# A change to a kernel

A Trainium2 kernel in Tile for eight cores. Each change is traced through the code before it is run; then its result is given, and at the end why.

## The inputs

From the reference program:

~~~python
kernel_name = 'mk_hybrid_d1_jaxref_r4_a27b57'
~~~

The reference program's inputs, by name, type and shape, before any split over the cores:

~~~text
L0_attn_a_x: bfloat16 [8, 512, 256]
L0_attn_a_Wq: bfloat16 [256, 256]
L0_attn_a_Wkv: bfloat16 [256, 256]
L0_attn_a_Wo: bfloat16 [256, 256]
L0_attn_a_bo: bfloat16 [256]
L0_attn_a_Wo0: bfloat16 [256, 256]
L0_attn_a_bo0: bfloat16 [256]
L0_attn_b_Wr: bfloat16 [256, 256]
L0_attn_b_Wk: bfloat16 [256, 256]
L0_attn_b_Wv: bfloat16 [256, 256]
L0_attn_b_Wg: bfloat16 [256, 256]
L0_attn_b_Wt: bfloat16 [256, 256]
L0_attn_b_Wa: bfloat16 [256, 256]
L0_attn_b_Wb: bfloat16 [256, 256]
L0_attn_b_Wo: bfloat16 [256, 256]
L0_attn_b_conv_w: bfloat16 [256, 1, 4]
L0_attn_b_base_decay: bfloat16 [256]
L0_attn_b_ln_weight: bfloat16 [256]
L0_ffn_w_up: bfloat16 [1024, 256]
L0_ffn_w_down: bfloat16 [256, 1024]
~~~

## The kernel

This version passes the check below. Parts that the changes do not touch are left out, as marked.

~~~python
import numpy as np
import ml_dtypes
import concourse.bass as bass
from concourse import mybir
from concourse.kernels.custom_comms.mesh import tile_mesh_allgather_device
A = mybir.AluOpType
F = mybir.ActivationFunctionType
X = mybir.AxisListType.X
f32 = mybir.dt.float32
# ... lines 10 to 16 stand in the diff
    a = ap.unsqueeze(axis)
    shape = list(a.shape)
    shape[axis] = n
    return a.to_broadcast(shape)
def _consts():
    p = np.arange(128)
    same = (p[:, None] // 16 == p[None, :] // 16).astype(np.float32)
    ident = np.eye(128, dtype=np.float32)
    ext = np.zeros((128, 16, 128), np.float32)
    for i in range(16):
        ext[:, i, :] = same * (p[None, :] % 16 == i)
# ... lines 28 to 41 left out
    first = b16(np.concatenate([ident, irep, masks.reshape(128, -1)], 1))
    late = b16(np.concatenate([-same, same / 16, ident * ehi, ident * (eps - ehi), np.ones((128, 128)), ext.reshape(128, -1)], 1))
    rot = np.concatenate([np.cos(fr), np.sin(fr), hm], 1).astype(np.float32)
    return first, late, rot
def kernel(tc, ins, outs):
    nc = tc.nc
    W = {k.replace("L0_", ""): v[:] for k, v in ins.items()}
    out = outs[0]
    first_np, late_np, rot_np = _consts()
    first_d = nc.inline_tensor(first_np, name="c_first")
# ... lines 52 to 57 stand in the diff
        early = ExitStack()
        ep = early.enter_context(tc.sbuf_pool(name="ep", bufs=1))
        xr = ep.tile([128, 4, 256], bf, name="xr")
        nc.sync.dma_start(out=xr[:], in_=W["attn_a_x"][0].rearrange("(a p) d -> p a d", p=128))
        wq = ep.tile([128, 2, 2, 256], bf, name="wq")
        nc.sync.dma_start(out=wq[:, 1], in_=W["attn_a_Wkv"].rearrange("(a p) d -> p a d", p=128))
        nc.sync.dma_start(out=wq[:, 0], in_=W["attn_a_Wq"].rearrange("(a p) d -> p a d", p=128))
        cf = cp.tile([128, first_np.shape[1]], bf, name="cf")
        nc.sync.dma_start(out=cf[:], in_=first_d[:, :])
        rot = ep.tile([128, rot_np.shape[1]], f32, name="rot")
        nc.sync.dma_start(out=rot[:], in_=rot_d[:, :])
        cl = cp.tile([128, late_np.shape[1]], bf, name="cl")
        tu = ep.tile([128, 2, 1024], bf, name="tu")
        td = ep.tile([128, 8, 256], bf, name="td")
        wbT = cp.tile([128, 8, 2, 256], bf, name="wbT")
# ... lines 73 to 75 left out
        for j, nm in enumerate(("Wb", "Wa", "Wv", "Wk", "Wt", "Wr", "Wg", "Wo")):
            nc.sync.dma_start_transpose(out=wbT[:, j], in_=W["attn_b_" + nm])
        wo = ep.tile([128, 2, 2, 256], bf, name="wo")
        for j, nm in enumerate(("attn_a_Wo0", "attn_a_Wo")):
# ... lines 80 to 89 left out
        lnw = cp.tile([128, 256], bf, name="lnw")
        nc.gpsimd.dma_start(out=lnw[:], in_=W["attn_b_ln_weight"].unsqueeze(0).to_broadcast([128, 256]))
        ident = cf[:, 0:128]
        irep = cf[0:64, 128:256]
        masks = cf[0:64, 256:1280].rearrange("p (m k) -> p m k", m=2)
        nblk, blk16, eI, eI2, ones = (cl[:, k * 128:(k + 1) * 128] for k in range(5))
        ext = cl[:, 640:640 + 2048].rearrange("p (i m) -> p i m", i=16)
# ... lines 97 to 101 left out
        def transposes(ps_pool, dst, srcs, eng):
# ... lines 103 to 106 left out
            src = pt[:, 0:n * 128]
            if len(dst.shape) == 3:
                src = src.rearrange("p (a b) -> p a b", a=dst.shape[1])
            if eng == "v":
                nc.vector.tensor_copy(out=dst, in_=src)
            else:
                nc.scalar.copy(out=dst, in_=src)
        def stats(xin):
            mv = sm.tile([128, 4, 2], f32, name="mv")
            st = sm.tile([128, 4, 6], f32, name="st")
            for t in range(4):
                nc.vector.bn_stats(out=st[:, t], in_=xin[:, t])
                nc.vector.bn_aggr(out=mv[:, t], in_=st[:, t])
            return mv
        def normalize(pool, xin, mv, r, nm):
            xn = pool.tile([128, 4, 256], bf, name=nm)
            for t in range(4):
                nc.vector.tensor_scalar(out=xn[:, t], in0=xin[:, t], scalar1=mv[:, t, 0:1], scalar2=r[:, t:t + 1], op0=A.subtract, op1=A.mult)
            return xn
        def to_T(pool, ps_pool, xn, nm):
            xT = pool.tile([128, 2, 512], bf, name=nm)
            for a in range(2):
                transposes(ps_pool, xT[:, a], [xn[:, t, a * 128:(a + 1) * 128] for t in range(4)], "v" if a else "s")
            return xT
# ... lines 131 to 136 stand in the diff
            ap = es.enter_context(tc.sbuf_pool(name="ap", bufs=1))
            aw = es.enter_context(tc.sbuf_pool(name="aw", bufs=3))
            ps = es.enter_context(tc.psum_pool(name="ps", bufs=2))
            pss = es.enter_context(tc.psum_pool(name="pss", bufs=4))
            pso = es.enter_context(tc.psum_pool(name="pso", bufs=2))
            mv = stats(xr)
            r = sm.tile([128, 4], f32, name="lnr")
            nc.scalar.activation(out=r[:], in_=mv[:, :, 1], func=F.Sqrt, bias=EPS5)
            nc.vector.reciprocal(out=r[:], in_=r[:])
            xn = normalize(ap, xr, mv, r, "xna")
            xT = to_T(ap, ps, xn, "xTa")
# ... lines 148 to 150 left out
            nc.vector.tensor_scalar(out=rv[:, :, 0], in0=wv[:, :, 1], scalar1=-1.0, scalar2=None, op0=A.mult)
            nc.vector.tensor_copy(out=rv[:, :, 1], in_=wv[:, :, 0])
            qk = []
            for m in (1, 0):
                dst = ap.tile([128, 2, 512], bf, name=f"qk{m}")
                for g in range(2):
                    tt = []
                    for wsrc, tab in ((wq, cos), (wrot, sin)):
                        p_ = pss.tile([128, 512], f32, name="s_ps")
                        for a in range(2):
                            nc.tensor.matmul(p_[:], wsrc[:, m, a, g * 128:(g + 1) * 128], xT[:, a], start=(a == 0), stop=(a == 1))
                        t_ = aw.tile([128, 512], f32, name="rt")
# ... lines 163 to 168 left out
            for g in range(2):
                for h in range(8):
                    src = qT[:, g].rearrange("p (s q) -> p s q", s=8)
# ... lines 172 to 177 left out
            for nm, src, dst_ in (("u", tu, wuT), ("d", td, wdT)):
                fl, dst = src[:].rearrange("p a b -> p (a b)"), dst_[:].rearrange("p a b -> p (a b)")
                ac = ap.tile([128, 1], f32, name="ac" + nm)
                nc.scalar.activation(out=dst, in_=fl, func=F.Abs, accum_out=ac[:])
                p_ = pss.tile([128, 512], f32, name="s_ps")
# ... lines 183 to 220 left out
                    P = aw.tile([128, 4, 128], bf, name="P")
# ... lines 222 to 243 left out
        def ffn(xin, xout, tag):
            with ExitStack() as es:
                fp = es.enter_context(tc.sbuf_pool(name="fp" + tag, bufs=1))
                fw = es.enter_context(tc.sbuf_pool(name="fw" + tag, bufs=3))
                ps = es.enter_context(tc.psum_pool(name="fps" + tag, bufs=2))
                pso = es.enter_context(tc.psum_pool(name="fpo" + tag, bufs=1))
                mv = stats(xin)
                l = sm.tile([128, 4], f32, name="lnl")
                nc.scalar.activation(out=l[:], in_=mv[:, :, 1], func=F.Sqrt)
                vr = sm.tile([128, 4], f32, name="vr")
                nc.scalar.activation(out=vr[:], in_=mv[:, :, 1], func=F.Sqrt, bias=EPS5)
                r = sm.tile([128, 4], f32, name="ffr")
                nc.vector.scalar_tensor_tensor(out=r[:], in0=vr[:], scalar=1e-8, in1=l[:], op0=A.mult, op1=A.add)
                nc.vector.reciprocal(out=r[:], in_=r[:])
                xn = normalize(fp, xin, mv, r, "xnf")
                xT = to_T(fp, ps, xn, "xTf")
                hT = fp.tile([128, 8, 512], bf, name="hT")
                ssq = pso.tile([128, 4], f32, name="ssq")
                for f in range(8):
                    p_ = ps.tile([128, 512], f32, name="pp")
                    for a in range(2):
                        nc.tensor.matmul(p_[:], wuT[:, a, f * 128:(f + 1) * 128], xT[:, a], start=(a == 0), stop=(a == 1))
                    nc.scalar.activation(out=hT[:, f], in_=p_[:], func=F.Gelu)
                    h2 = fw.tile([128, 512], bf, name="h2")
                    nc.vector.tensor_tensor(out=h2[:], in0=hT[:, f], in1=hT[:, f], op=A.mult)
                    for t in range(4):
                        nc.tensor.matmul(ssq[:, t:t + 1], h2[:, t * 128:(t + 1) * 128], ones[:, 0:1], start=(f == 0 and t == 0), stop=(f == 7 and t == 3), skip_group_check=True)
                sc = sm.tile([128, 4], f32, name="fsc")
                nc.scalar.activation(out=sc[:], in_=ssq[:], func=F.Sqrt, scale=1.0 / 1024)
                nc.vector.tensor_scalar(out=sc[:], in0=sc[:], scalar1=1e-8, scalar2=None, op0=A.add)
                nc.vector.reciprocal(out=sc[:], in_=sc[:])
                for t in range(4):
                    p_ = ps.tile([128, 512], f32, name="pp")
                    for f in range(8):
                        nc.tensor.matmul(p_[:, 0:256], hT[:, f, t * 128:(t + 1) * 128], wdT[:, f], start=(f == 0), stop=(f == 7))
                    nc.vector.scalar_tensor_tensor(out=xout[:, t], in0=p_[:, 0:256], scalar=sc[:, t:t + 1], in1=xin[:, t], op0=A.mult, op1=A.add)
        ffn(x1, x2, "1")
        early.close()
        L, WU, S = 58, 48, 8
        T = L + WU
        CHUNKS = (0, 10, 22, 34, 46, 58)
        NFILL = 1
        C = 2 * S
        with ExitStack() as es:
            bp = es.enter_context(tc.sbuf_pool(name="bp", bufs=1))
            KK = bp.tile([128, L, 9, 2], bf, name="KK")
            BB = bp.tile([128, L, 9, 2], bf, name="BB")
            rT = bp.tile([128, 2, 512], bf, name="rT")
            gT = bp.tile([128, 2, 512], bf, name="gT")
            kL = bp.tile([128, L, 9, 2], bf, name="kL")
            vL = bp.tile([128, L, 9, 2], bf, name="vL")
            wL = bp.tile([128, L, 9, 2], bf, name="wL")
            KV = bp.tile([128, 16, L, 18], bf, name="KV")
            WR = bp.tile([128, 16, L, 18], bf, name="WR")
            xg = bp.tile([128, 4, 256], f32, name="xg")
            kd = nc.dram_tensor("kd", [2, 128, L, 18], bf)
            for t_ in (kL, vL, wL):
                nc.gpsimd.memset(t_[:, WU:L, 8, :], 0.0)
            with ExitStack() as e2:
                pp = e2.enter_context(tc.sbuf_pool(name="pp", bufs=1))
                pw = e2.enter_context(tc.sbuf_pool(name="pw", bufs=2))
                ps = e2.enter_context(tc.psum_pool(name="bps", bufs=2))
                mv = stats(x2)
                r = sm.tile([128, 4], f32, name="bR")
                nc.scalar.activation(out=r[:], in_=mv[:, :, 1], func=F.Sqrt, bias=EPS5)
                nc.vector.reciprocal(out=r[:], in_=r[:])
                xn = normalize(pp, x2, mv, r, "xnb")
                xT = pp.tile([128, 2, 515], bf, name="xTb")
                nc.vector.memset(xT[:, :, 0:3], 0.0)
                for a in range(2):
                    transposes(ps, xT[:, a, 3:515], [xn[:, t, a * 128:(a + 1) * 128] for t in range(4)], "v" if a else "s")
                def proj(j, g):
                    p_ = ps.tile([128, 512], f32, name="pp")
                    for a in range(2):
                        nc.tensor.matmul(p_[:], wbT[:, j, a, g * 128:(g + 1) * 128], xT[:, a, 3:515], start=(a == 0), stop=(a == 1))
                    return p_
                def perm(ap_, dst, g):
                    nt = 8 * L
                    yield ap_[:, 0:nt].rearrange("p (s l) -> p l s", l=L), dst[:, :, 0:8, g], lambda o: o[:, 0:nt].rearrange("p (s l) -> p l s", l=L)
                    yield ap_[:, nt:512], dst[:, 0:512 - nt, 8, g], lambda o: o[:, nt:512]
                ebd = pp.tile([128, 2], f32, name="ebd")
                nc.scalar.activation(out=ebd[:], in_=bd[:], func=F.Exp, scale=-1.0)
                for g in range(2):
                    p_ = proj(4, g)
# ... lines 328 to 334 left out
                    p_ = proj(3, g)
                    for src, dst, _ in perm(p_[:], kL, g):
                        nc.scalar.copy(out=dst, in_=src)
                    p_ = proj(2, g)
# ... lines 339 to 342 left out
                for lo, hi in zip(CHUNKS, CHUNKS[1:]):
                    for k, t_ in enumerate((KV, WR)):
                        for h in range(8):
                            src = bcast(kd[k, h * 16:(h + 1) * 16, lo:hi].rearrange("i l c -> i (l c)"), 16, 0)
                            (nc.sync if h % 2 else nc.sync).dma_start(out=t_[h * 16:(h + 1) * 16, :, lo:hi].rearrange("p i l c -> p i (l c)"), in_=src)
                for g in range(2):
                    p_ = proj(0, g)
# ... lines 350 to 354 left out
                    for src, dst, v_ in perm(p2[:], BB, g):
                        nc.vector.tensor_tensor(out=dst, in0=src, in1=v_(kf[:]), op=A.mult)
                    for j, dst in ((5, rT), (6, gT)):
                        p_ = proj(j, g)
                        th = pw.tile([128, 512], f32, name="th")
                        nc.scalar.activation(out=th[:], in_=p_[:], func=F.Tanh, scale=0.5)
                        nc.gpsimd.tensor_scalar(out=dst[:, g], in0=th[:], scalar1=0.5, scalar2=0.5, op0=A.mult, op1=A.add)
                dg = pp.tile([128, 2, 4, 128], bf, name="dg")
                cs = pp.tile([128, 2, 4], f32, name="cs")
                nc.vector.tensor_scalar(out=cs[:], in0=cw[:], scalar1=0.1, scalar2=None, op0=A.mult)
                for a in range(2):
                    for k in range(4):
                        nc.gpsimd.tensor_scalar(out=dg[:, a, k], in0=ident, scalar1=cs[:, a, k:k + 1], scalar2=None, op0=A.mult)
                for t in range(4):
                    p_ = ps.tile([128, 512], f32, name="pp")
                    for a in range(2):
                        for k in range(4):
                            nc.tensor.matmul(p_[:, a * 128:(a + 1) * 128], xT[:, a, t * 128 + k:t * 128 + k + 128], dg[:, a, k], start=(k == 0), stop=(k == 3))
# ... lines 373 to 621 stand in the diff
            (nc.sync, nc.scalar)[b % 2].dma_start(out=out[b].rearrange("(a p) d -> p a d", p=128), in_=every[:, b].rearrange("p (a d) -> p a d", a=4))
~~~

## The check

Each version is built for the chip and then run in the instruction-level simulator with its race detector on. The run must end, and the outputs must be finite and agree with the reference within bounds. A version can fail by a data race, a semaphore race, a deadlock, NaN or inf, wrong values, a read of memory that it has not written, or a refusal by the build. The simulator fills memory that was never written with NaN and refuses most reads of bytes that still belong to an earlier tile. Tile gives a tile its slot at its first write; tiles of one tag take their slots in the order in which the code first writes them, while other ready work may be reordered; a deadlock over slots is found when the kernel is built.

## Change 1, to the kernel above

~~~diff
--- before.py
+++ after.py
@@ -10,7 +10,8 @@
 bf = mybir.dt.bfloat16
 u16 = mybir.dt.uint16
 NEG = -1.0e30
-HTOL2, HMAX = 0.25e10, 573.0
+HTOL, HMAX = 0.5e5, 573.0
+GROUPS = (0, 16, 30, 42, 50, 54)
 def input_shard_spec():
     return {"L0_attn_a_x": (("core_a", "core_b", "hbm"), None, None)}
 def bcast(ap, n, axis):
@@ -52,6 +53,7 @@
     late_d = nc.inline_tensor(late_np, name="c_late")
     rot_d = nc.inline_tensor(rot_np, name="c_rot")
     from contextlib import ExitStack
+    from types import SimpleNamespace
     with ExitStack() as top:
         cp = top.enter_context(tc.sbuf_pool(name="cp", bufs=1))
         sm = top.enter_context(tc.sbuf_pool(name="sm", bufs=2))
@@ -131,6 +133,7 @@
         x1 = ep.tile([128, 4, 256], f32, name="x1")
         x2 = cp.tile([128, 4, 256], f32, name="x2")
         x3 = cp.tile([128, 4, 256], f32, name="x3")
+        mine = cp.tile([128, 4, 256], bf, name="mine")
         wuT = cp.tile([128, 2, 1024], bf, name="wuT")
         wdT = cp.tile([128, 8, 256], bf, name="wdT")
         with ExitStack() as es:
@@ -373,249 +376,271 @@
                     nc.vector.tensor_tensor(out=xg[:, t], in0=p_[:, 0:256], in1=xn[:, t], op=A.add)
                     nc.gpsimd.tensor_tensor(out=xg[:, t], in0=xg[:, t], in1=x2[:, t], op=A.add)
             oT = bp.tile([128, 2, 512], bf, name="oTb")
+            keep = bp.tile([128, 6, 16, C], bf, name="keep")
+            env = SimpleNamespace()
+            E_ = mybir.EngineType
+            ENGINES = {E_.PE, E_.DVE, E_.Activation, E_.Pool}
+            def scan_pools(es_, tag, first):
+                env.hp = es_.enter_context(tc.sbuf_pool(name="hp" + tag, bufs=1))
+                env.hr = es_.enter_context(tc.sbuf_pool(name="hr" + tag, bufs=2))
+                env.sw = es_.enter_context(tc.sbuf_pool(name="sw" + tag, bufs=3))
+                pp_ = es_.enter_context(tc.psum_pool(name="sp" + tag, bufs=1))
+                if first:
+                    env.H0 = env.hp.tile([128, 2, WU, 16, 8], bf, name="H0")
+                env.warm = pp_.tile([128, 512], f32, name="warm")
+                env.Pt = [pp_.tile([128, 16, 8], f32, name=f"P{x}") for x in range(2)]
+                env.Ut = [pp_.tile([128, 16, 8], f32, name=f"U{x}") for x in range(2)]
+                env.Qt = [pp_.tile([128, 2, 16, 8], f32, name=f"Q{x}") for x in range(2)]
+                env.xt = pp_.tile([128, 2, 256], f32, name="xt")
+            def kv_unit(ch, i, n=1):
+                lo, hi = CHUNKS[ch:ch + 2]
+                v = KV[:, i:i + n, lo:hi].rearrange("p i l c -> p i (l c)")
+                nc.vector.tensor_tensor(out=v, in0=v, in1=bcast(vL[:, lo:hi].rearrange("p l s g -> p (l s g)"), n, 1), op=A.mult)
+            def col(tile_, x, tau):
+                q, l = divmod(tau, L)
+                return tile_[:, :, l, 2 * q + 8 * x:2 * q + 8 * x + 8]
+            def colb(tile_, x, tau):
+                q, l = divmod(tau, L)
+                return bcast(tile_[:, l].rearrange("p s g -> p (s g)")[:, 2 * q + 8 * x:2 * q + 8 * x + 8], 16, 1)
+            def extract(Hu, Hd, n, parts):
+                for k, H in enumerate((Hu, Hd)):
+                    for i in range(16):
+                        yield "pe"
+                        rhs = H(i)
+                        o_ = env.xt[:, k, 0:n]
+                        if len(rhs.shape) == 4:
+                            o_ = o_.rearrange("p (a l c) -> p a l c", a=2, c=8)
+                        else:
+                            o_ = o_.rearrange("p (l c) -> p l c", c=2)
+                        nc.tensor.matmul(o_, ext[:, i], rhs, start=(i == 0), stop=(i == 15), skip_group_check=True)
+                rd = env.hp.tile([128, 256], f32, name="rd")
+                for k in range(0, n, 28):
+                    yield "dve"
+                    nc.vector.reciprocal(out=rd[:, k:min(n, k + 28)], in_=env.xt[:, 1, k:min(n, k + 28)])
+                yield "dve"
+                of = env.hp.tile([128, 256], f32, name="of")
+                nc.vector.scalar_tensor_tensor(out=of[:, 0:n], in0=env.xt[:, 0, 0:n], scalar=16e-5, in1=rd[:, 0:n], op0=A.mult, op1=A.mult)
+                for src, dst, rr in parts(of[:, 0:n]):
+                    yield "dve"
+                    nc.vector.tensor_tensor(out=dst, in0=src, in1=rr, op=A.mult)
+            def parts0(of):
+                for g in range(2):
+                    yield of.rearrange("p (l g) -> p g l", g=2)[:, g], oT[:, g, 0:WU], rT[:, g, 0:WU]
+            def parts1(k, n):
+                def f(of):
+                    for g in range(2):
+                        v = lambda t_: t_[:, g, WU:512].rearrange("p (a s l) -> p a s l", a=2, l=L)[:, :, :, k:k + n]
+                        o = of.rearrange("p (a l s g) -> p g a s l", a=2, s=4, g=2)[:, g]
+                        yield o, v(oT), v(rT)
+                return f
+            class Side:
+                def __init__(self):
+                    self.q, self.kind = [], None
+                def add(self, gen):
+                    self.q.append(gen)
+                    if len(self.q) == 1:
+                        self.kind = next(gen)
+                def go(self, kind, n=1):
+                    k = 0
+                    while self.q and k < n and (kind is None or self.kind == kind):
+                        try:
+                            self.kind = next(self.q[0])
+                        except StopIteration:
+                            self.q.pop(0)
+                            self.kind = next(self.q[0]) if self.q else None
+                        k += 1
+                    return k
+            class Stream:
+                def __init__(self, x, u, ed):
+                    self.x, self.u, self.ed = x, u, ed
+                    self.dprev = None
+                def t(self, nm, dt=bf):
+                    return env.sw.tile([128, 16, 8], dt, name=f"{nm}{self.x}")[:]
+            def run(t0, t1, ust, edst, first):
+                side, hist = Side(), {}
+                todo = [(ch, i) for ch in range(1, 5) for i in range(16)] if first else []
+                st = [Stream(x, ust[x], edst[x]) for x in range(2)]
+                def ring(k, x, tau):
+                    g = max(k_ for k_ in range(len(GROUPS)) if GROUPS[k_] <= tau - WU)
+                    if g not in hist:
+                        hist[g] = (env.hr.tile([128, 2, 16, 16, 8], bf, name="HU"), env.hr.tile([128, 2, 16, 16, 8], bf, name="HD"))
+                    return hist[g][k][:, x, tau - WU - GROUPS[g]]
+                def place(k, s_, tau, nm):
+                    if tau >= WU:
+                        return ring(k, s_.x, tau)
+                    if first and s_.x == 0:
+                        return env.H0[:, k, tau]
+                    return s_.t(nm)
+                def rescale(tau):
+                    return tau % 4 == 3 and tau - 1 > t0
+                def kv_at(s_, tau):
+                    return s_.kv if rescale(tau) else col(KV, s_.x, tau)
+                def half(X, tau, Y, ytau):
+                    go = X is not None and tau < t1
+                    fin = Y is not None and ytau < t1
+                    if X is not None:
+                        sq = X.t("sq")
+                        fresh = tau > t0
+                        if fresh:
+                            X.u = place(0, X, tau, "u")
+                        nc.scalar.activation(out=sq, in_=env.Ut[X.x][:] if fresh else X.u, func=F.Square)
+                        if fresh:
+                            nc.scalar.copy(out=X.u, in_=env.Ut[X.x][:])
+                        if rescale(tau):
+                            edr = X.t("edr")
+                            nc.vector.tensor_tensor(out=edr, in0=X.ed, in1=X.rho, op=A.mult)
+                            X.ed = edr
+                    if Y is not None:
+                        Dp = env.Qt[Y.x][:, 1]
+                        nc.tensor.matmul(Dp, ident, Y.ed, start=True, stop=False, skip_group_check=True)
+                        nc.tensor.matmul(Dp, ident, Y.sr, start=False, stop=True, skip_group_check=True)
+                        edo = place(1, Y, ytau, "ed")
+                        nc.scalar.activation(out=edo, in_=Dp, func=F.Copy, scale=1e-5)
+                        Y.ed = edo
+                    if X is not None:
+                        Q = env.Qt[X.x][:, 0]
+                        nc.tensor.matmul(Q, blk16, sq, start=True, stop=True, skip_group_check=True)
+                        X.sr = X.t("sr")
+                        nc.scalar.activation(out=X.sr, in_=Q, func=F.Sqrt)
+                    if fin:
+                        dk = Y.t("dk")
+                        nc.vector.tensor_tensor(out=dk, in0=Y.sr, in1=kv_at(Y, ytau + 1), op=A.mult)
+                        pb = Y.t("pb")
+                        nc.vector.tensor_tensor(out=pb, in0=env.Pt[Y.x][:], in1=Y.bb if rescale(ytau + 1) else colb(BB, Y.x, ytau + 1), op=A.mult)
+                        U = env.Ut[Y.x]
+                        nc.tensor.matmul(U[:], ident, Y.z, start=True, stop=False)
+                        nc.tensor.matmul(U[:], ident, Y.ws, start=False, stop=False)
+                        nc.tensor.matmul(U[:], ident, dk, start=False, stop=False)
+                        nc.tensor.matmul(U[:], ident, pb, start=False, stop=True)
+                    if go:
+                        m = X.t("m")
+                        nc.vector.tensor_tensor(out=m, in0=X.u, in1=colb(KK, X.x, tau + 1), op=A.mult)
+                        nc.tensor.matmul(env.Pt[X.x][:], nblk, m, start=True, stop=True)
+                    if go and rescale(tau + 2):
+                        rt = X.t("rho", u16)
+                        nc.vector.tensor_scalar(out=rt, in0=X.ed.bitcast(u16), scalar1=-1.0, scalar2=30376.0, op0=A.mult, op1=A.add)
+                        X.rho, X.wr, X.kv = rt.bitcast(bf), X.t("wr"), X.t("kv")
+                        nc.vector.tensor_tensor(out=X.wr, in0=X.rho, in1=col(WR, X.x, tau + 2), op=A.mult)
+                        nc.vector.tensor_tensor(out=X.kv, in0=X.rho, in1=col(KV, X.x, tau + 2), op=A.mult)
+                        busy = True
+                    else:
+                        busy = False
+                    if go and rescale(tau + 1):
+                        X.bb = X.t("bb")
+                        nc.vector.tensor_tensor(out=X.bb, in0=X.rho, in1=colb(BB, X.x, tau + 1), op=A.mult)
+                    if todo and tau >= CHUNKS[todo[0][0] - 1] and tau >= 1 and not busy:
+                        kv_unit(*todo.pop(0))
+                    elif not busy:
+                        side.go("dve")
+                    if go:
+                        X.ws, X.z = X.t("ws"), X.t("z")
+                        nc.gpsimd.tensor_tensor(out=X.ws, in0=X.u, in1=X.wr if rescale(tau + 1) else col(WR, X.x, tau + 1), op=A.mult)
+                        nc.gpsimd.tensor_tensor(out=X.z, in0=X.ed, in1=kv_at(X, tau + 1), op=A.mult)
+                    k = side.go("pe", 4)
+                    if X is not None:
+                        for _ in range(NFILL - k):
+                            nc.tensor.matmul(env.warm[:, 0:128], blk16, sq, start=True, stop=True)
+                    if X is not None and (tau == t1 or (first and tau == WU - 1)):
+                        o = 0 if tau < t1 else 3
+                        for j, t_ in enumerate((X.u, X.ed)):
+                            nc.gpsimd.tensor_copy(out=keep[:, o + j, :, 8 * X.x:8 * X.x + 8], in_=t_)
+                    if Y is not None:
+                        if (first and ytau == WU - 1) or ytau == t1:
+                            nc.gpsimd.tensor_copy(out=keep[:, 2 if ytau < t1 else 5, :, 8 * Y.x:8 * Y.x + 8], in_=edo)
+                    if Y is not None and Y.x == 1:
+                        if first and ytau == WU - 1:
+                            side.add(extract(lambda i: env.H0[:, 0, :, i, 0:2], lambda i: env.H0[:, 1, :, i, 0:2], 2 * WU, parts0))
+                        for k, (lo, hi) in enumerate(zip(GROUPS, GROUPS[1:] + (L,))):
+                            if ytau - WU == hi - 1:
+                                hu, hd = hist[k]
+                                n = hi - lo
+                                side.add(extract(lambda i, hu=hu, n=n: hu[:, :, 0:n, i, :], lambda i, hd=hd, n=n: hd[:, :, 0:n, i, :], 16 * n, parts1(lo, n)))
+                for tau in range(t0, t1 + 1):
+                    half(st[0], tau, st[1] if tau > t0 else None, tau - 1)
+                    half(st[1], tau, st[0], tau)
+                half(None, t1, st[1], t1)
+                side.go(None, 1000)
+            def handoff_flag(tag, ps_, eng):
+                ck = bp.tile([128, 3, 16, C - 2], f32, name="ck")
+                lo, hi = keep[:, :, :, 0:C - 2], keep[:, :, :, 2:C]
+                tt = lambda o, a, b, op: eng.tensor_tensor(out=ck[:, o], in0=a, in1=b, op=op)
+                tt(0, hi[:, 0], lo[:, 5], A.mult)
+                tt(1, lo[:, 3], hi[:, 2], A.mult)
+                tt(2, hi[:, 2], lo[:, 5], A.mult)
+                tt(0, ck[:, 0], ck[:, 1], A.subtract)
+                eng.tensor_scalar(out=ck[:, 2], in0=ck[:, 2], scalar1=HTOL, scalar2=None, op0=A.mult)
+                tt(2, ck[:, 2], ck[:, 2], A.mult)
+                tt(1, ck[:, 0], ck[:, 0], A.mult)
+                tt(1, ck[:, 1], ck[:, 2], A.is_gt)
+                fl = bp.tile([128, 2], f32, name="fl")
+                nc.vector.tensor_reduce(out=fl[:, 0:1], in_=ck[:, 1].rearrange("p i c -> p (i c)"), op=A.add, axis=X)
+                nc.vector.tensor_reduce(out=ck[:, 0, :, 0:2], in_=ck[:, 1].rearrange("p i (s g) -> p i g s", g=2), op=A.add, axis=X)
+                nc.vector.tensor_reduce(out=fl[:, 1:2], in_=ck[:, 0, :, 0:2], op=A.max, axis=mybir.AxisListType.XY)
+                nc.vector.tensor_scalar(out=fl[:, 1:2], in0=fl[:, 1:2], scalar1=2.5, scalar2=1e5, op0=A.is_gt, op1=A.mult)
+                fb = bp.tile([128, 1], bf, name="fb")
+                nc.vector.tensor_tensor(out=fb[:], in0=fl[:, 0:1], in1=fl[:, 1:2], op=A.add)
+                p_ = ps_.tile([128, 1], f32, name="fp" + tag)
+                nc.tensor.matmul(p_[:], ones, fb[:], start=True, stop=True)
+                fi = bp.tile([1, 1], mybir.dt.int32, name="fi" + tag)
+                nc.vector.tensor_scalar(out=fi[:], in0=p_[0:1, 0:1], scalar1=HMAX, scalar2=None, op0=A.is_gt)
+                return fi
+            def load_flag(fi):
+                return nc.values_load(fi[0:1, 0:1], min_val=0, max_val=1)
+            def redo():
+                fu = env.hp.tile([128, 2, 2, 16, 8], bf, name="fu")
+                for k in range(2):
+                    nc.vector.tensor_copy(out=keep[:, k, :, 2:C], in_=keep[:, 3 + k, :, 0:C - 2])
+                    for x in range(2):
+                        nc.vector.tensor_copy(out=fu[:, k, x], in_=keep[:, k, :, 8 * x:8 * x + 8])
+                nc.vector.tensor_copy(out=keep[:, 2, :, 2:C], in_=keep[:, 5, :, 0:C - 2])
+                with tc.manual_schedule(engines=ENGINES):
+                    run(WU - 1, T - 1, (fu[:, 0, 0], fu[:, 0, 1]), (fu[:, 1, 0], fu[:, 1, 1]), False)
+            def output(tag):
+                with ExitStack() as e2:
+                    pw = e2.enter_context(tc.sbuf_pool(name="ow" + tag, bufs=2))
+                    ps = e2.enter_context(tc.psum_pool(name="ops" + tag, bufs=2))
+                    og = pw.tile([128, 2, 512], bf, name="og")
+                    nc.vector.tensor_tensor(out=og[:], in0=oT[:], in1=gT[:], op=A.mult)
+                    for t in range(4):
+                        p_ = ps.tile([128, 512], f32, name="pp")
+                        for g in range(2):
+                            nc.tensor.matmul(p_[:, 0:256], og[:, g, t * 128:(t + 1) * 128], wbT[:, 7, g], start=(g == 0), stop=(g == 1))
+                        jk = pw.tile([128, 256], f32, name="jk")
+                        ss = pw.tile([128, 1], f32, name="ss")
+                        nc.scalar.activation(out=jk[:], in_=p_[:, 0:256], func=F.Square, accum_out=ss[:])
+                        nc.scalar.activation(out=ss[:], in_=ss[:], func=F.Sqrt, scale=1.0 / 256)
+                        nc.vector.tensor_scalar(out=ss[:], in0=ss[:], scalar1=1e-6, scalar2=None, op0=A.add)
+                        nc.vector.reciprocal(out=ss[:], in_=ss[:])
+                        y = pw.tile([128, 256], f32, name="y")
+                        nc.vector.scalar_tensor_tensor(out=y[:], in0=p_[:, 0:256], scalar=ss[:], in1=lnw[:], op0=A.mult, op1=A.mult)
+                        nc.vector.tensor_tensor(out=x3[:, t], in0=y[:], in1=xg[:, t], op=A.add)
+                ffn(x3, mine, tag)
             with ExitStack() as e2:
-                hp_ = e2.enter_context(tc.sbuf_pool(name="hp", bufs=1))
-                hr = e2.enter_context(tc.sbuf_pool(name="hr", bufs=2))
-                sw = e2.enter_context(tc.sbuf_pool(name="sw", bufs=3))
-                ps1 = e2.enter_context(tc.psum_pool(name="sp1", bufs=1))
-                H0 = hp_.tile([128, 2, WU, 16, 8], bf, name="H0")
-                keep = hp_.tile([128, 6, 16, C], bf, name="keep")
-                warm = ps1.tile([128, 512], f32, name="warm")
-                Pt = [ps1.tile([128, 16, 8], f32, name=f"P{x}") for x in range(2)]
-                Ut = [ps1.tile([128, 16, 8], f32, name=f"U{x}") for x in range(2)]
-                Qt = [ps1.tile([128, 2, 16, 8], f32, name=f"Q{x}") for x in range(2)]
-                xt = ps1.tile([128, 2, 256], f32, name="xt")
-                def kv_unit(ch, i, n=1):
-                    lo, hi = CHUNKS[ch:ch + 2]
-                    v = KV[:, i:i + n, lo:hi].rearrange("p i l c -> p i (l c)")
-                    nc.vector.tensor_tensor(out=v, in0=v, in1=bcast(vL[:, lo:hi].rearrange("p l s g -> p (l s g)"), n, 1), op=A.mult)
-                def col(tile_, x, tau):
-                    q, l = divmod(tau, L)
-                    return tile_[:, :, l, 2 * q + 8 * x:2 * q + 8 * x + 8]
-                def colb(tile_, x, tau):
-                    q, l = divmod(tau, L)
-                    return bcast(tile_[:, l].rearrange("p s g -> p (s g)")[:, 2 * q + 8 * x:2 * q + 8 * x + 8], 16, 1)
-                def extract(Hu, Hd, n, parts):
-                    for k, H in enumerate((Hu, Hd)):
-                        for i in range(16):
-                            yield "pe"
-                            rhs = H(i)
-                            o_ = xt[:, k, 0:n]
-                            if len(rhs.shape) == 4:
-                                o_ = o_.rearrange("p (a l c) -> p a l c", a=2, c=8)
-                            else:
-                                o_ = o_.rearrange("p (l c) -> p l c", c=2)
-                            nc.tensor.matmul(o_, ext[:, i], rhs, start=(i == 0), stop=(i == 15), skip_group_check=True)
-                    rd = hp_.tile([128, 256], f32, name="rd")
-                    for k in range(0, n, 22):
-                        yield "dve"
-                        nc.vector.reciprocal(out=rd[:, k:min(n, k + 22)], in_=xt[:, 1, k:min(n, k + 22)])
-                    yield "dve"
-                    of = hp_.tile([128, 256], f32, name="of")
-                    nc.vector.scalar_tensor_tensor(out=of[:, 0:n], in0=xt[:, 0, 0:n], scalar=16e-5, in1=rd[:, 0:n], op0=A.mult, op1=A.mult)
-                    for src, dst, rr in parts(of[:, 0:n]):
-                        yield "dve"
-                        nc.vector.tensor_tensor(out=dst, in0=src, in1=rr, op=A.mult)
-                def parts0(of):
-                    for g in range(2):
-                        yield of.rearrange("p (l g) -> p g l", g=2)[:, g], oT[:, g, 0:WU], rT[:, g, 0:WU]
-                def parts1(k, n):
-                    def f(of):
-                        for g in range(2):
-                            v = lambda t_: t_[:, g, WU:512].rearrange("p (a s l) -> p a s l", a=2, l=L)[:, :, :, k * 16:k * 16 + n]
-                            o = of.rearrange("p (a l s g) -> p g a s l", a=2, s=4, g=2)[:, g]
-                            for a in range(2):
-                                yield o[:, a], v(oT)[:, a], v(rT)[:, a]
-                    return f
-                class Side:
-                    def __init__(self):
-                        self.q, self.kind = [], None
-                    def add(self, gen):
-                        self.q.append(gen)
-                        if len(self.q) == 1:
-                            self.kind = next(gen)
-                    def go(self, kind, n=1):
-                        k = 0
-                        while self.q and k < n and (kind is None or self.kind == kind):
-                            try:
-                                self.kind = next(self.q[0])
-                            except StopIteration:
-                                self.q.pop(0)
-                                self.kind = next(self.q[0]) if self.q else None
-                            k += 1
-                        return k
-                class Stream:
-                    def __init__(self, x, u, ed):
-                        self.x, self.u, self.ed = x, u, ed
-                        self.dprev = None
-                    def t(self, nm, dt=bf):
-                        return sw.tile([128, 16, 8], dt, name=f"{nm}{self.x}")[:]
-                def run(t0, t1, ust, edst, first):
-                    side, hist = Side(), {}
-                    todo = [(ch, i) for ch in range(1, 5) for i in range(16)] if first else []
-                    st = [Stream(x, ust[x], edst[x]) for x in range(2)]
-                    def ring(k, x, tau):
-                        g = (tau - WU) // 16
-                        if g not in hist:
-                            hist[g] = (hr.tile([128, 2, 16, 16, 8], bf, name="HU"), hr.tile([128, 2, 16, 16, 8], bf, name="HD"))
-                        return hist[g][k][:, x, (tau - WU) % 16]
-                    def place(k, s_, tau, nm):
-                        if tau >= WU:
-                            return ring(k, s_.x, tau)
-                        if first and s_.x == 0:
-                            return H0[:, k, tau]
-                        return s_.t(nm)
-                    def rescale(tau):
-                        return tau % 4 == 3 and tau - 1 > t0
-                    def kv_at(s_, tau):
-                        return s_.kv if rescale(tau) else col(KV, s_.x, tau)
-                    def half(X, tau, Y, ytau):
-                        go = X is not None and tau < t1
-                        fin = Y is not None and ytau < t1
-                        if X is not None:
-                            sq = X.t("sq")
-                            fresh = tau > t0
-                            if fresh:
-                                X.u = place(0, X, tau, "u")
-                            nc.scalar.activation(out=sq, in_=Ut[X.x][:] if fresh else X.u, func=F.Square)
-                            if fresh:
-                                nc.scalar.copy(out=X.u, in_=Ut[X.x][:])
-                            if rescale(tau):
-                                edr = X.t("edr")
-                                nc.vector.tensor_tensor(out=edr, in0=X.ed, in1=X.rho, op=A.mult)
-                                X.ed = edr
-                        if Y is not None:
-                            Dp = Qt[Y.x][:, 1]
-                            nc.tensor.matmul(Dp, ident, Y.ed, start=True, stop=False, skip_group_check=True)
-                            nc.tensor.matmul(Dp, ident, Y.sr, start=False, stop=True, skip_group_check=True)
-                            edo = place(1, Y, ytau, "ed")
-                            nc.scalar.activation(out=edo, in_=Dp, func=F.Copy, scale=1e-5)
-                            Y.ed = edo
-                        if X is not None:
-                            Q = Qt[X.x][:, 0]
-                            nc.tensor.matmul(Q, blk16, sq, start=True, stop=True, skip_group_check=True)
-                            X.sr = X.t("sr")
-                            nc.scalar.activation(out=X.sr, in_=Q, func=F.Sqrt)
-                        if fin:
-                            dk = Y.t("dk")
-                            nc.vector.tensor_tensor(out=dk, in0=Y.sr, in1=kv_at(Y, ytau + 1), op=A.mult)
-                            pb = Y.t("pb")
-                            nc.vector.tensor_tensor(out=pb, in0=Pt[Y.x][:], in1=Y.bb if rescale(ytau + 1) else colb(BB, Y.x, ytau + 1), op=A.mult)
-                            U = Ut[Y.x]
-                            nc.tensor.matmul(U[:], ident, Y.z, start=True, stop=False)
-                            nc.tensor.matmul(U[:], ident, Y.ws, start=False, stop=False)
-                            nc.tensor.matmul(U[:], ident, dk, start=False, stop=False)
-                            nc.tensor.matmul(U[:], ident, pb, start=False, stop=True)
-                        if go:
-                            m = X.t("m")
-                            nc.vector.tensor_tensor(out=m, in0=X.u, in1=colb(KK, X.x, tau + 1), op=A.mult)
-                            nc.tensor.matmul(Pt[X.x][:], nblk, m, start=True, stop=True)
-                        if go and rescale(tau + 2):
-                            rt = X.t("rho", u16)
-                            nc.vector.tensor_scalar(out=rt, in0=X.ed.bitcast(u16), scalar1=-1.0, scalar2=30376.0, op0=A.mult, op1=A.add)
-                            X.rho, X.wr, X.kv = rt.bitcast(bf), X.t("wr"), X.t("kv")
-                            nc.vector.tensor_tensor(out=X.wr, in0=X.rho, in1=col(WR, X.x, tau + 2), op=A.mult)
-                            nc.vector.tensor_tensor(out=X.kv, in0=X.rho, in1=col(KV, X.x, tau + 2), op=A.mult)
-                            busy = True
-                        else:
-                            busy = False
-                        if go and rescale(tau + 1):
-                            X.bb = X.t("bb")
-                            nc.vector.tensor_tensor(out=X.bb, in0=X.rho, in1=colb(BB, X.x, tau + 1), op=A.mult)
-                        if todo and tau >= CHUNKS[todo[0][0] - 1] and tau >= 1 and not busy:
-                            kv_unit(*todo.pop(0))
-                        elif not busy:
-                            side.go("dve")
-                        if go:
-                            X.ws, X.z = X.t("ws"), X.t("z")
-                            nc.gpsimd.tensor_tensor(out=X.ws, in0=X.u, in1=X.wr if rescale(tau + 1) else col(WR, X.x, tau + 1), op=A.mult)
-                            nc.gpsimd.tensor_tensor(out=X.z, in0=X.ed, in1=kv_at(X, tau + 1), op=A.mult)
-                        k = side.go("pe", 2)
-                        if X is not None:
-                            for _ in range(NFILL - k):
-                                nc.tensor.matmul(warm[:, 0:128], blk16, sq, start=True, stop=True)
-                        if X is not None and (tau == t1 or (first and tau == WU - 1)):
-                            o = 0 if tau < t1 else 3
-                            for j, t_ in enumerate((X.u, X.ed)):
-                                nc.gpsimd.tensor_copy(out=keep[:, o + j, :, 8 * X.x:8 * X.x + 8], in_=t_)
-                        if Y is not None:
-                            if (first and ytau == WU - 1) or ytau == t1:
-                                nc.gpsimd.tensor_copy(out=keep[:, 2 if ytau < t1 else 5, :, 8 * Y.x:8 * Y.x + 8], in_=edo)
-                        if Y is not None and Y.x == 1:
-                            if first and ytau == WU - 1:
-                                side.add(extract(lambda i: H0[:, 0, :, i, 0:2], lambda i: H0[:, 1, :, i, 0:2], 2 * WU, parts0))
-                            k, n = divmod(ytau - WU, 16)
-                            if ytau >= WU and (n == 15 or ytau == t1):
-                                hu, hd = hist[k]
-                                side.add(extract(lambda i, hu=hu, n=n: hu[:, :, 0:n + 1, i, :], lambda i, hd=hd, n=n: hd[:, :, 0:n + 1, i, :], 16 * (n + 1), parts1(k, n + 1)))
-                    for tau in range(t0, t1 + 1):
-                        half(st[0], tau, st[1] if tau > t0 else None, tau - 1)
-                        half(st[1], tau, st[0], tau)
-                    half(None, t1, st[1], t1)
-                    side.go(None, 1000)
+                scan_pools(e2, "a", True)
                 kv_unit(0, 0, 16)
-                ed0 = hp_.tile([128, 16, 8], bf, name="ed0")
+                ed0 = env.hp.tile([128, 16, 8], bf, name="ed0")
                 nc.vector.memset(ed0[:], 1e-5)
-                nc.vector.tensor_copy(out=H0[:, 0, 0], in_=col(KV, 0, 0))
-                E_ = mybir.EngineType
-                with tc.manual_schedule(engines={E_.PE, E_.DVE, E_.Activation, E_.Pool}):
-                    run(0, T - 1, (H0[:, 0, 0], col(KV, 1, 0)), (ed0[:], ed0[:]), True)
-                def handoff_flag(k):
-                    ck = hp_.tile([128, 3, 16, C - 2], f32, name="ck")
-                    lo, hi = keep[:, :, :, 0:C - 2], keep[:, :, :, 2:C]
-                    nc.vector.tensor_tensor(out=ck[:, 0], in0=hi[:, 0], in1=lo[:, 5], op=A.mult)
-                    nc.vector.tensor_tensor(out=ck[:, 1], in0=lo[:, 3], in1=hi[:, 2], op=A.mult)
-                    nc.vector.tensor_tensor(out=ck[:, 2], in0=hi[:, 2], in1=lo[:, 5], op=A.mult)
-                    nc.vector.tensor_tensor(out=ck[:, 0], in0=ck[:, 0], in1=ck[:, 1], op=A.subtract)
-                    nc.vector.scalar_tensor_tensor(out=ck[:, 2], in0=ck[:, 2], scalar=HTOL2, in1=ck[:, 2], op0=A.mult, op1=A.mult)
-                    nc.vector.tensor_tensor(out=ck[:, 1], in0=ck[:, 0], in1=ck[:, 0], op=A.mult)
-                    nc.vector.tensor_tensor(out=ck[:, 1], in0=ck[:, 1], in1=ck[:, 2], op=A.is_gt)
-                    fl = sw.tile([128, 2], f32, name="fl")
-                    nc.vector.tensor_reduce(out=fl[:, 0:1], in_=ck[:, 1].rearrange("p i c -> p (i c)"), op=A.add, axis=X)
-                    nc.vector.tensor_reduce(out=ck[:, 0, :, 0:2], in_=ck[:, 1].rearrange("p i (s g) -> p i g s", g=2), op=A.add, axis=X)
-                    nc.vector.tensor_reduce(out=fl[:, 1:2], in_=ck[:, 0, :, 0:2], op=A.max, axis=mybir.AxisListType.XY)
-                    nc.vector.tensor_scalar(out=fl[:, 1:2], in0=fl[:, 1:2], scalar1=2.5, scalar2=1e5, op0=A.is_gt, op1=A.mult)
-                    fb = sw.tile([128, 1], bf, name="fb")
-                    nc.vector.tensor_tensor(out=fb[:], in0=fl[:, 0:1], in1=fl[:, 1:2], op=A.add)
-                    p_ = warm
-                    nc.tensor.matmul(p_[:, 0:1], ones, fb[:], start=True, stop=True)
-                    fi = hp_.tile([1, 1], mybir.dt.int32, name=f"fi{k}")
-                    nc.vector.tensor_scalar(out=fi[:], in0=p_[0:1, 0:1], scalar1=HMAX, scalar2=None, op0=A.is_gt)
-                    return nc.values_load(fi[0:1, 0:1], min_val=0, max_val=1)
-                def redo():
-                    fu = hp_.tile([128, 2, 2, 16, 8], bf, name="fu")
-                    for k in range(2):
-                        nc.vector.tensor_copy(out=keep[:, k, :, 2:C], in_=keep[:, 3 + k, :, 0:C - 2])
-                        for x in range(2):
-                            nc.vector.tensor_copy(out=fu[:, k, x], in_=keep[:, k, :, 8 * x:8 * x + 8])
-                    nc.vector.tensor_copy(out=keep[:, 2, :, 2:C], in_=keep[:, 5, :, 0:C - 2])
-                    with tc.manual_schedule(engines={E_.PE, E_.DVE, E_.Activation, E_.Pool}):
-                        run(WU - 1, T - 1, (fu[:, 0, 0], fu[:, 0, 1]), (fu[:, 1, 0], fu[:, 1, 1]), False)
-                with tc.If(handoff_flag(0) > 0):
+                nc.vector.tensor_copy(out=env.H0[:, 0, 0], in_=col(KV, 0, 0))
+                with tc.manual_schedule(engines=ENGINES):
+                    run(0, T - 1, (env.H0[:, 0, 0], col(KV, 1, 0)), (ed0[:], ed0[:]), True)
+            with ExitStack() as e2:
+                fps = e2.enter_context(tc.psum_pool(name="fga", bufs=1))
+                fi = handoff_flag("a", fps, nc.gpsimd)
+                output("2")
+            with tc.If(load_flag(fi) > 0):
+                with ExitStack() as e2:
+                    scan_pools(e2, "b", False)
                     redo()
-                    with tc.If(handoff_flag(1) > 0):
-                        with tc.For_i(0, S - 2, 1):
+                with ExitStack() as e2:
+                    fps = e2.enter_context(tc.psum_pool(name="fgb", bufs=1))
+                    fi2 = handoff_flag("b", fps, nc.vector)
+                with tc.If(load_flag(fi2) > 0):
+                    with tc.For_i(0, S - 2, 1):
+                        with ExitStack() as e2:
+                            scan_pools(e2, "c", False)
                             redo()
-            with ExitStack() as e2:
-                pw = e2.enter_context(tc.sbuf_pool(name="ow", bufs=2))
-                ps = e2.enter_context(tc.psum_pool(name="ops", bufs=2))
-                nc.vector.tensor_tensor(out=oT[:], in0=oT[:], in1=gT[:], op=A.mult)
-                for t in range(4):
-                    p_ = ps.tile([128, 512], f32, name="pp")
-                    for g in range(2):
-                        nc.tensor.matmul(p_[:, 0:256], oT[:, g, t * 128:(t + 1) * 128], wbT[:, 7, g], start=(g == 0), stop=(g == 1))
-                    jk = pw.tile([128, 256], f32, name="jk")
-                    ss = pw.tile([128, 1], f32, name="ss")
-                    nc.scalar.activation(out=jk[:], in_=p_[:, 0:256], func=F.Square, accum_out=ss[:])
-                    nc.scalar.activation(out=ss[:], in_=ss[:], func=F.Sqrt, scale=1.0 / 256)
-                    nc.vector.tensor_scalar(out=ss[:], in0=ss[:], scalar1=1e-6, scalar2=None, op0=A.add)
-                    nc.vector.reciprocal(out=ss[:], in_=ss[:])
-                    y = pw.tile([128, 256], f32, name="y")
-                    nc.vector.scalar_tensor_tensor(out=y[:], in0=p_[:, 0:256], scalar=ss[:], in1=lnw[:], op0=A.mult, op1=A.mult)
-                    nc.vector.tensor_tensor(out=x3[:, t], in0=y[:], in1=xg[:, t], op=A.add)
+                output("3")
         lp = top.enter_context(tc.sbuf_pool(name="lp", bufs=1))
-        mine = lp.tile([128, 4, 256], bf, name="mine")
-        ffn(x3, mine, "2")
         every = lp.tile([128, 8, 1024], bf, name="every")
         tile_mesh_allgather_device(tc, every[:], mine[:].rearrange("p a b -> p (a b)"), "R p f -> S p R f", replica_groups=[list(range(8))])
         for b in range(8):
~~~

### Trace

1. The hunks, in order.
   - Constants: `HTOL2` becomes `HTOL = 0.5e5`, and `GROUPS = (0, 16, 30, 42, 50, 54)` is added.
   - Import of `SimpleNamespace`.
   - `mine` moves from pool `lp` to `cp` (bf16, 2048 B per partition).
   - `keep` moves to `bp`. The scan pools are built by `scan_pools`. Their PSUM tiles are `warm`, two `P`, two `U`, two `Q` and `xt`.
   - `extract`: reciprocal pieces go from 22 to 28 columns. `parts1` yields 2 pieces in place of 4.
   - `ring` uses `GROUPS`, with tags `HU` and `HD` at bufs=2. `side.go("pe", 4)` replaces 2.
   - The handoff test takes an engine argument. The output runs before the `If` and again inside it.

2. Constants. (0.5e5)^2 = 2.5e9 = 0.25e10, the old `HTOL2`. The new code scales `ck[:, 2]` by HTOL and then squares it, which gives the same bound.

3. PSUM in the scan: 1 + 2 + 2 + 2 + 1 = 8 banks. `fga` opens after `e2` closes. During `output` there is `fga` 1 + `ops` 2 = 3. Then `ops` closes and `ffn` takes `fps` 4 (two tags, `pt` and `pp`) + `fpo` 1, with `fga` giving 6. This fits.

4. GpSimd operands in `handoff_flag("a", fps, nc.gpsimd)`: `ck` and `keep` are both in SBUF. The reductions and the PSUM read stay on `nc.vector`. The operands are legal.

5. `parts1` shapes. `o` is [p, a, s, l] and `v(oT)` is [p, 2, 4, n]: the same shape, with three free dims. n sums to 16+14+12+8+4+4 = 58 = L, so oT is fully covered. `xt` takes at most 256 columns of each half, within the one bank.

6. Ring lifetime. Each of `HU` and `HD` has two slots, so group g+2 takes group g's slot, and every read of group g must come before that first write. Does the emission keep that order? Inside `tc.manual_schedule(engines=ENGINES)` the code's order is the engines' order. Group k's extract is queued at the end of `half(st[0], tau, st[1], tau-1)` where ytau - 48 == hi - 1, the last group's at the end of `half(None, t1, st[1], t1)`. Name halves 98a (X = stream 0) and 98b (X = stream 1).

7. Pace. Each half gives up to 4 "pe" steps. It gives one "dve" step unless `busy`, that is `rescale(tau + 2)`, tau % 4 == 1. `go("dve")` comes before `go("pe", 4)` in a half. An extract has 32 pe steps (16 reading HU, then 16 reading HD), then ceil(cols/28) + 1 + 2 dve steps. Does `todo` still take dve places? Its last chunk becomes eligible at tau 34. 16 units at 6 per 4 taus end by about tau 45, before WU = 48.

8. First trips.
   - H0 extract: added at 48a; pe 48b to 52a; dve 4+1+2 = 7 steps: 52b, 54a, 54b, 55a, 55b, 56a, 56b. Queue empty.
   - Group 0 (hi 16): added at 64a; pe 64b to 68a; 256 columns give 10+1+2 = 13 dve steps: 68b, 70a to 72b (6), 74a to 76b (6). Done at 76b. Group 2 first writes at tau 78, so HU and HD of group 0 are free.
   - Group 1 (hi 30): added at 78a; pe 78b to 82a; 224 columns give 8+1+2 = 11 steps: 82b to 84b (5), 86a to 88b (6). Done at 88b. Group 3 starts at tau 90, so the slots are free.

9. Middle trip, group 2 (hi 42, 192 columns). It is added at 90a, and its pe steps run 90b to 94a. The dve steps are 7+1+2 = 10: 94b, 95a, 95b, 96a, 96b, none at 97, 98a, 98b, 99a, 99b, 100a. The tenth, at 100a, raises `StopIteration`, and `self.kind = next(self.q[0])` then starts the next extract at "pe". Group 4 starts at tau 98, and group 2's pe reads ended at 94a, so that reuse is in order.

10. Group 3 (hi 50, taus 90 to 97). It is added at 98a behind group 2, because `Side.go` serves only `self.q[0]`. Its pe steps begin at 100a, after the dve call of that half:
    - 100a, 100b, 101a, 101b: 16 matmuls, all of k=0, so `HU` of group 3 is finished.
    - 102a: tau - WU = 54, so `ring` makes group 5. `nc.scalar.copy(out=X.u, ...)` first writes HU of group 5, and all HU reads of group 3 are already emitted. At the end of 102a come HD matmuls i = 0 to 3.
    - 102b: Y is stream 0 with ytau = 102, and `edo = place(1, Y, ytau, "ed")` followed by `nc.scalar.activation(out=edo, in_=Dp, ...)` first writes HD of group 5. HD reads i = 4 to 15 of group 3 are still to be emitted.

11. Could the other slot serve? HD of group 4 holds taus 98 to 101, and its extract was queued at 102a behind group 3's, so none of its reads has been emitted. Both HD slots have outstanding readers at 102b.

12. Could the engines run through anyway? ACT stops at the `edo` activation, waiting for release of group 3's HD. PE goes on in 102b: the Q matmul needs `sq`, which ACT issued before `edo`; U needs `Y.z`, `Y.ws`, `dk` and `pb` from stream 0, whose `Y.sr` came in 102a. The 4 side matmuls, i = 4 to 7, can run. Then in 103a comes `nc.tensor.matmul(Dp, ident, Y.sr, ...)` for stream 1, whose `X.sr` is written on ACT after the blocked `edo` of 102b. The Trainium skill's PSUM page says that ScalarE queues are strict FIFO and that matmuls start in program order. PE therefore waits for ACT, ACT waits for the release, and the release needs matmuls i = 8 to 15 behind PE's waiting one. The cycle is closed.

13. Does step 7 overstate the delay? With an empty queue, group 3 would have the 8 halves 98b to 102a, exactly 32 matmuls, just enough. The 4 dve steps of group 2 left after 98a push its start to 100a, leaving 5 halves and 20 matmuls. Busy taus only slow dve and `todo` is empty, so nothing speeds this up. The cycle does not depend on data or timing.

14. Old ring for comparison: groups of 16 taus left ample halves for each extract, so this pressure comes from the short groups 8, 4, 4.

15. Remaining places. `keep` columns are written at tau 47 and at t1 in `run` before `handoff_flag` reads them. `mine` is written by `ffn` before the allgather on both paths. `redo` calls `run` with the same GROUPS and meets the same cycle at 102b. `og` is a fresh tile, so `oT` survives for the second output.

16. Weighing: steps 2 to 5 and 15 show no fault. Steps 10 to 12 give a slot cycle over tag `HD`, certain in the unconditional first scan and met before any output value. The forecast is a deadlock, likely reported at build.

Verdict before the run: it deadlocks (chance of passing: 6 in 100).

### Result

The version was refused by the build.

~~~text
AssertionError: tensor_tensor on nc.gpsimd: is_gt with in0 dt.float32, in1 dt.float32 and out dt.float32 has no Pool-engine datapath: with a floating-point out the Pool engine runs only pow, or add, subtract and mult on floating-point inputs (neuron-cc: NCC_IBIR766 "the Pool engine only supports pow/add/subtract/mult for float TensorTensor", or NCC_IXCG966 / NCC_IXCG083 when in0 is a 32- or 64-bit integer); use nc.vector.tensor_tensor
~~~

## Trying a fix

The message rejects is_gt between two float32 inputs with float32 output on nc.gpsimd. The change made that call: handoff_flag("a", fps, nc.gpsimd) sends tt(1, ck[:, 1], ck[:, 2], A.is_gt) to Pool, where a floating-point `tensor_tensor` has only pow, add, subtract and mult. As a `tensor_tensor` the comparison must run on nc.vector; the other eng calls only mult or subtract, and the second handoff_flag call already passes nc.vector. Step 4 checked only where the operands lie. This refusal comes while the code is traced, so it hides steps 10 to 12, whose counts hold: group 3 starts at 100a, and 20 matmuls precede the HD write of group 5 at 102b. Eight pe steps per half supply all 32 in time; a third ring slot would cost 16384 bytes per partition.

~~~diff
--- before.py
+++ after.py
@@ -537,5 +537,5 @@
                         nc.gpsimd.tensor_tensor(out=X.ws, in0=X.u, in1=X.wr if rescale(tau + 1) else col(WR, X.x, tau + 1), op=A.mult)
                         nc.gpsimd.tensor_tensor(out=X.z, in0=X.ed, in1=kv_at(X, tau + 1), op=A.mult)
-                    k = side.go("pe", 4)
+                    k = side.go("pe", 8)
                     if X is not None:
                         for _ in range(NFILL - k):
@@ -572,5 +572,5 @@
                 tt(2, ck[:, 2], ck[:, 2], A.mult)
                 tt(1, ck[:, 0], ck[:, 0], A.mult)
-                tt(1, ck[:, 1], ck[:, 2], A.is_gt)
+                nc.vector.tensor_tensor(out=ck[:, 1], in0=ck[:, 1], in1=ck[:, 2], op=A.is_gt)
                 fl = bp.tile([128, 2], f32, name="fl")
                 nc.vector.tensor_reduce(out=fl[:, 0:1], in_=ck[:, 1].rearrange("p i c -> p (i c)"), op=A.add, axis=X)
~~~

VectorE takes the comparison, and Tile orders it after Pool's mult. With eight steps, group 2 reads from 90b to 92a and its ten dve steps end at 99a; group 3 then reads from 99a to 100b, before group 5 writes at 102a and 102b. redo keeps the same pace. The PSUM count stays at 8 banks. Remaining risks are SBUF space, since keep and mine now stay beside the scan pools, and faults in the conditional arms. A pass is more likely than not. Chance of passing: 72 in 100.

The patched version passed the check.

The run confirms that the patched version passes; it was not run on a chip. The comparison on `nc.vector` cures the refusal and gives up only that operation's place on Pool. The pace of 8 replaces the change's 4; its need was not tested alone, so the slot cycle is unproven. The forecast's "`keep` and `mine` now stay beside the scan pools" is wrong for `keep`: it already lay in `hp_` during the scan.

## Why change 1 failed

The deciding rule comes from the message: it judges an operation together with its types, wherever the operands lie. Before the change the same comparison stood as `nc.vector.tensor_tensor(... op=A.is_gt)`, and the engine protected it there. The change made the engine a parameter of `handoff_flag` and took the comparison along with the products and the subtraction, which Pool does run.

On a chip. The build refuses this version, so no program exists and nothing reaches a chip.

The trace in hindsight. Step 4 went wrong. It noted "`ck` and `keep` are both in SBUF" and closed with "The operands are legal", assuming that every operation passed to `eng` exists on Pool. The diff replaces an explicit `nc.vector` `A.is_gt` with one on `eng`, and the float `nc.gpsimd.tensor_tensor` calls printed elsewhere use only `A.mult` and `A.add`. That made `A.is_gt` the operation to question.

Step 16 repeated the error by counting step 4 among those that "show no fault", and ranked the slot cycle first. This assertion about a single instruction is met while the code is traced, before slots are allotted, so the refusal likely comes earlier in any case.

The counts of steps 9, 10 and 12 hold, but no run showed the cycle over `HD`: the refusal came first, and the patched version changed the pace together with the comparison.

To carry over. When a change moves a `tensor_tensor` to `nc.gpsimd`, or makes its engine a parameter, check each operation together with its input and output types against what Pool runs, as well as where the operands lie. A float `tensor_tensor` with `is_gt` is refused there by the build.
